# Pairwise dot-product kernel in raw Bass: trimmed matmul operands, a one-time PSUM clear, and per-unit stores of the last units

A Trainium2 kernel in raw Bass, reviewed for correctness before it was run.

## The reference

~~~python
import numpy as np
import jax
import jax.numpy as jnp
def _softmax(x, axis=-1):
    return jax.nn.softmax(x, axis=axis)
def _gelu(x):
    return jax.nn.gelu(x, approximate=True)
def _silu(x):
    return jax.nn.silu(x)
def _sigmoid(x):
    return jax.nn.sigmoid(x)
def _layernorm(x, axis=-1, eps=1e-5):
    m = jnp.mean(x, axis=axis, keepdims=True)
    v = jnp.var(x, axis=axis, keepdims=True)
    return (x - m) / jnp.sqrt(v + eps)
def _scatter_add(tgt, idx, src, axis=0):
    return tgt.at[idx].add(src)
def _segment_sum(src, seg, n):
    return jax.ops.segment_sum(src, seg, n)
kernel_name = 'mk_rec_standalone_d1_rec_687f8a'
def setup_inputs(seed: int = 0):
    np.random.seed(seed)
    _w = jnp.asarray
    def _rec_inputs():
        import jax
        import jax.numpy as jnp
        _rk = jax.random.key(seed)
        r_x = 1.50771e-05 + 1.00003 * jax.random.normal(jax.random.fold_in(_rk, 1), (16384, 32, 128), jnp.float32)
        return r_x
    r_x = _rec_inputs()
    def _L0_rec_setup():
        import jax, jax.numpy as jnp
        import numpy as np
        N_FEATS = 32
        EMBED_D = 128
        BATCH = 16384
        SELF_INTERACTION = False
        key = jax.random.key(seed)
        x = jax.random.normal(key, (BATCH, N_FEATS, EMBED_D), dtype=jnp.float32)
        return {'x': x}
    _L0_rec_all = _L0_rec_setup()
    _L0_rec_in = {k: v for k, v in _L0_rec_all.items() if k in ()}
    del _L0_rec_all
    return {
        "r_x": r_x,
    }
def reference(r_x):
    import jax
    import jax.numpy as jnp
    def _L0_rec_ref(x):
        import jax, jax.numpy as jnp
        import numpy as np
        N_FEATS = 32
        EMBED_D = 128
        BATCH = 16384
        SELF_INTERACTION = False
        B, N, D = x.shape
        dot = jnp.einsum('bnd,bmd->bnm', x, x)
        k = 0 if SELF_INTERACTION else 1
        iu, ju = jnp.triu_indices(N, k=k)
        flat = dot[:, iu, ju]
        return flat
    y = _L0_rec_ref(r_x)
    return y
_drawn_inputs = setup_inputs
def setup_inputs(seed=0):
    import zlib
    import numpy as np
    out = dict(_drawn_inputs(seed))
    spreads = {}
    factors = {}
    for name, (base, spread) in spreads.items():
        noise = np.random.default_rng([zlib.crc32(name.encode()), seed]).standard_normal(out[name].shape)
        drawn = base * np.exp(spread * noise) if base else spread * noise
        out[name] = jnp.asarray(drawn.astype(out[name].dtype))
    for name, factor in factors.items():
        out[name] = (out[name] * factor).astype(out[name].dtype)
    return out
~~~

## The kernel before

This version passed the check below.

~~~python
import concourse.bass as bass
from concourse import mybir
from contextlib import ExitStack
BATCH, FEATS, DIM = 16384, 32, 128
PARTITIONS = 128
PAIRS = FEATS * (FEATS - 1) // 2
ROWS = FEATS - 1
ABOVE = FEATS - 1
SAMPLES_PER_TILE = PARTITIONS // FEATS
TILE_COLS = SAMPLES_PER_TILE * FEATS
TILES_PER_UNIT = 16
SPLIT = 4
PLAIN = TILES_PER_UNIT - SPLIT
TILES_PER_BANK = 2
UNIT_COLS = TILES_PER_UNIT * TILE_COLS
SAMPLES_PER_UNIT = TILES_PER_UNIT * SAMPLES_PER_TILE
UNITS = BATCH // SAMPLES_PER_UNIT
RING = 8
HALVES = 2
FIRST_PARTS = 4
UNITS_PER_GROUP = 16
GROUPS = UNITS // UNITS_PER_GROUP
PACKS = 2
TURN = PACKS * UNITS_PER_GROUP
TILES_PER_GROUP = UNITS_PER_GROUP * TILES_PER_UNIT
GROUP_SIZE = PAIRS * SAMPLES_PER_TILE * TILES_PER_GROUP
WHOLE_UNITS = 4
WHOLE_TILES = WHOLE_UNITS * TILES_PER_UNIT
LAST_TILES = TILES_PER_GROUP - WHOLE_TILES
OUT_SIZE = PAIRS * (BATCH - WHOLE_TILES * SAMPLES_PER_TILE)
def row_start(i):
    return sum(FEATS - 1 - r for r in range(i))
def pairwise_dots_kernel(nc: bass.Bass, x_t: bass.AP, out: bass.AP, whole_out: bass.AP):
    fp32, fp32r, bf16 = mybir.dt.float32, mybir.dt.float32r, mybir.dt.bfloat16
    ALU = mybir.AluOpType
    ctx = ExitStack()
    with ctx:
        def sem(name):
            return ctx.enter_context(nc.semaphore(name))
        def sbuf(name, shape, dtype=fp32):
            return ctx.enter_context(nc.sbuf_tensor(name, shape, dtype))
        def psum(name, shape):
            return ctx.enter_context(nc.psum_tensor(name, shape, fp32))
        x = sbuf("x", [DIM, RING, UNIT_COLS])
        parts = sbuf("parts", [DIM, HALVES, SPLIT, 2, TILE_COLS], fp32r)
        lows = sbuf("lows", [DIM, HALVES, SPLIT, TILE_COLS], bf16)
        plain = psum("plain", [PARTITIONS, HALVES, PLAIN * TILE_COLS])
        split = psum("split", [PARTITIONS, SPLIT, 2, TILE_COLS])
        blocks = sbuf("blocks", [PARTITIONS, HALVES, 2, SPLIT, FEATS])
        turned = sbuf("turned", [PARTITIONS, HALVES, SPLIT, FEATS])
        partial = sbuf("partial", [PARTITIONS, HALVES, SPLIT, FEATS])
        packed = sbuf("packed", [PARTITIONS, PACKS, ABOVE, TILES_PER_GROUP])
        whole = sbuf("whole", [PARTITIONS, ABOVE, WHOLE_TILES])
        x_loaded = [sem(f"x_loaded{b}") for b in range(RING)]
        first_loaded = [sem(f"first_loaded{n}") for n in range(FIRST_PARTS)]
        high_ready = sem("high_ready")
        low_ready = sem("low_ready")
        lows_ready = sem("lows_ready")
        plain_ready = sem("plain_ready")
        split_ready = sem("split_ready")
        act_copied = sem("act_copied")
        dve_copied = sem("dve_copied")
        split_copied = sem("split_copied")
        terms_ready = sem("terms_ready")
        split_packed = sem("split_packed")
        stored = [sem(f"stored{b}") for b in range(PACKS)]
        sp_stored = sem("sp_stored")
        whole_stored = sem("whole_stored")
        block = ctx.enter_context(nc.Block())
        def products(pe, turn, first):
            for b in range(RING):
                unit = turn * RING + b
                half = b % HALVES
                if not (first and b == 0):
                    pe.wait_ge(x_loaded[b], (turn + (b != 0)) * 16)
                if not first or b >= HALVES:
                    pe.wait_ge(act_copied, unit - HALVES + 1)
                    pe.wait_ge(dve_copied, unit - HALVES + 1)
                for t in range(PLAIN):
                    if first and b == 0 and t % (TILES_PER_UNIT // FIRST_PARTS) == 0:
                        pe.wait_ge(first_loaded[t // (TILES_PER_UNIT // FIRST_PARTS)], 16)
                    cols = slice(t * TILE_COLS, (t + 1) * TILE_COLS)
                    last = nc.tensor.matmul(
                        plain[:, half, cols].rearrange("p (s j) -> p s j", j=FEATS)[:, :, 1:],
                        x[:, b, cols], x[:, b, cols].rearrange("p (s j) -> p s j", j=FEATS)[:, :, 1:],
                        start=True, stop=True)
                last.then_inc(plain_ready, 1)
                pe.wait_ge(low_ready, unit + 1)
                pe.wait_ge(lows_ready, unit + 1)
                if not first or b >= 1:
                    pe.wait_ge(split_copied, unit)
                for t in range(SPLIT):
                    nc.tensor.matmul(split[:, t, :, :], parts[:, half, t, 0, :], parts[:, half, t, :, :],
                                     start=t % TILES_PER_BANK == 0, stop=False, skip_group_check=True)
                for t in range(SPLIT):
                    last = nc.tensor.matmul(split[:, t, 0, :], lows[:, half, t, :], lows[:, half, t, :],
                                            start=False, stop=True, skip_group_check=True)
                last.then_inc(split_ready, 1)
        @block.tensor
        def _(pe):
            products(pe, 0, True)
            with pe.Fori(1, UNITS // RING) as turn:
                products(pe, turn, False)
        def place(rows, k, last):
            group, n = divmod(k, UNITS_PER_GROUP)
            if last and k >= TURN - WHOLE_UNITS:
                n -= UNITS_PER_GROUP - WHOLE_UNITS
                return whole[rows, :, n * TILES_PER_UNIT:(n + 1) * TILES_PER_UNIT]
            return packed[rows, group, :, n * TILES_PER_UNIT:(n + 1) * TILES_PER_UNIT]
        def pack_plain(copy, samples, k, last_turn):
            for s in samples:
                rows = slice(s * FEATS, (s + 1) * FEATS)
                own = plain[rows, k % HALVES, :].rearrange("p (t s j) -> p s j t", s=SAMPLES_PER_TILE, j=FEATS)
                last = copy(place(rows, k, last_turn)[:, :, 0:PLAIN], own[:, s, 1:, :])
            return last
        def wait_for_pack(eng, turn, k, first):
            if k % UNITS_PER_GROUP == 0 and not first:
                eng.wait_ge(stored[k // UNITS_PER_GROUP], turn * ROWS * 16)
        split_cols = slice(PLAIN * TILE_COLS, UNIT_COLS)
        ACT_SAMPLES, DVE_SAMPLES = (0,), (1, 2, 3)
        def high_parts(act, turn, k, first):
            unit = turn * TURN + k
            b = k % RING
            if first and k == 0:
                act.wait_ge(first_loaded[FIRST_PARTS - 1], 16)
            else:
                act.wait_ge(x_loaded[b], (turn * (TURN // RING) + k // RING + (b != 0)) * 16)
            if not first or k >= HALVES:
                act.wait_ge(split_ready, unit - HALVES + 1)
            nc.scalar.copy(parts[:, k % HALVES, :, 0, :],
                           x[:, b, split_cols].rearrange("p (t c) -> p t c", c=TILE_COLS)).then_inc(high_ready, 1)
        def low_copies(act, turn, k):
            act.wait_ge(low_ready, turn * TURN + k + 1)
            nc.scalar.copy(lows[:, k % HALVES, :, :],
                           parts[:, k % HALVES, :, 1, :].bitcast(fp32)).then_inc(lows_ready, 1)
        def act_turn(act, turn, first, last):
            for k in range(TURN):
                unit = turn * TURN + k
                if not (last and k == TURN - 1):
                    high_parts(act, turn, k + 1, first)
                wait_for_pack(act, turn, k, first)
                act.wait_ge(plain_ready, unit + 1)
                pack_plain(nc.scalar.copy, ACT_SAMPLES, k, last).then_inc(act_copied, 1)
                act.wait_ge(split_ready, unit + 1)
                if not first or k >= HALVES:
                    act.wait_ge(split_packed, unit - HALVES + 1)
                for s in range(SAMPLES_PER_TILE):
                    rows = slice(s * FEATS, (s + 1) * FEATS)
                    own = split[rows, :, :, s * FEATS:(s + 1) * FEATS].rearrange("p t m j -> p m t j")
                    copied = nc.scalar.copy(blocks[rows, k % HALVES, :, :, :], own)
                copied.then_inc(split_copied, 1)
                if not (last and k == TURN - 1):
                    low_copies(act, turn, k + 1)
        @block.scalar
        def _(act):
            high_parts(act, 0, 0, True)
            low_copies(act, 0, 0)
            act_turn(act, 0, True, False)
            with act.Fori(1, UNITS // TURN - 1) as turn:
                act_turn(act, turn, False, False)
            act_turn(act, UNITS // TURN - 1, False, True)
            act.wait_ge(act_copied, UNITS)
            act.wait_ge(split_packed, UNITS)
            act.dma_start(whole_out, whole[:, :, :]).then_inc(whole_stored, 16)
            act.wait_ge(whole_stored, 16)
        def low_parts(dve, turn, k):
            dve.wait_ge(high_ready, turn * TURN + k + 1)
            xs = x[:, k % RING, split_cols].rearrange("p (t c) -> p t c", c=TILE_COLS)
            nc.vector.tensor_tensor(parts[:, k % HALVES, :, 1, :], xs, parts[:, k % HALVES, :, 0, :].bitcast(fp32),
                                    ALU.subtract).then_inc(low_ready, 1)
        def dve_turn(dve, turn, first, last):
            for k in range(TURN):
                unit = turn * TURN + k
                half = k % HALVES
                if not (last and k == TURN - 1):
                    low_parts(dve, turn, k + 1)
                wait_for_pack(dve, turn, k, first)
                dve.wait_ge(plain_ready, unit + 1)
                pack_plain(nc.vector.tensor_copy, DVE_SAMPLES, k, last).then_inc(dve_copied, 1)
                dve.wait_ge(split_copied, unit + 1)
                nc.vector.transpose(turned[:, half, :, :], blocks[:, half, 1, :, :]).then_inc(terms_ready, 1)
                nc.vector.tensor_tensor(partial[:, half, :, :], blocks[:, half, 0, :, :], blocks[:, half, 1, :, :],
                                        ALU.add).then_inc(terms_ready, 1)
                dve.wait_ge(terms_ready, 2 * unit + 2)
                nc.vector.tensor_tensor(place(slice(0, PARTITIONS), k, last)[:, :, PLAIN:],
                                        partial[:, half, :, 1:].rearrange("p t j -> p j t"),
                                        turned[:, half, :, 1:].rearrange("p t j -> p j t"),
                                        ALU.add).then_inc(split_packed, 1)
        @block.vector
        def _(dve):
            low_parts(dve, 0, 0)
            dve_turn(dve, 0, True, False)
            with dve.Fori(1, UNITS // TURN - 1) as turn:
                dve_turn(dve, turn, False, False)
            dve_turn(dve, UNITS // TURN - 1, False, True)
        def store_row(eng, group, buffer, i, tiles):
            n = FEATS - 1 - i
            start = group * GROUP_SIZE + SAMPLES_PER_TILE * tiles * row_start(i)
            row = out[bass.ds(start, SAMPLES_PER_TILE * n * tiles)].rearrange("(s j t) -> s j t", j=n, t=tiles)
            scores = packed[i:PARTITIONS:FEATS, buffer, i:, 0:tiles]
            if tiles == TILES_PER_GROUP:
                return eng.dma_start(row.rearrange("s j t -> s (j t)"), scores.rearrange("s j t -> s (j t)"))
            return eng.dma_start(row, scores)
        def wait_packed(eng, units):
            eng.wait_ge(act_copied, units)
            eng.wait_ge(split_packed, units)
        LAST, LAST_BUFFER = GROUPS - 1, (GROUPS - 1) % PACKS
        SP_ROWS = [i for i in range(ROWS) if i % 5 < 3]
        POOL_ROWS = [i for i in range(ROWS) if i % 5 >= 3]
        @block.sync
        def _(sp):
            for n in range(FIRST_PARTS):
                part = slice(n * UNIT_COLS // FIRST_PARTS, (n + 1) * UNIT_COLS // FIRST_PARTS)
                sp.dma_start(x[:, 0, part], x_t[0, :, part]).then_inc(first_loaded[n], 16)
            for b in range(1, RING):
                sp.dma_start(x[:, b, :], x_t[b]).then_inc(x_loaded[b], 16)
            with sp.Fori(1, UNITS // RING) as turn:
                for b in range(RING):
                    sp.wait_ge(split_ready, (turn - 1) * RING + b + 1)
                    sp.dma_start(x[:, b, :], x_t[turn * RING + b]).then_inc(x_loaded[b], 16)
            wait_packed(sp, UNITS - WHOLE_UNITS)
            for i in SP_ROWS:
                store_row(sp, LAST, LAST_BUFFER, i, LAST_TILES).then_inc(sp_stored, 16)
            sp.wait_ge(sp_stored, 16 * len(SP_ROWS))
        @block.gpsimd
        def _(pool):
            def store_group(group, buffer):
                wait_packed(pool, (group + 1) * UNITS_PER_GROUP)
                for i in range(ROWS):
                    store_row(pool, group, buffer, i, TILES_PER_GROUP).then_inc(stored[buffer], 16)
            with pool.Fori(0, GROUPS // PACKS - 1) as turn:
                for buffer in range(PACKS):
                    store_group(turn * PACKS + buffer, buffer)
            store_group(LAST - 1, 1 - LAST_BUFFER)
            wait_packed(pool, UNITS - WHOLE_UNITS)
            for i in POOL_ROWS:
                store_row(pool, LAST, LAST_BUFFER, i, LAST_TILES).then_inc(stored[LAST_BUFFER], 16)
            pool.wait_ge(stored[1 - LAST_BUFFER], GROUPS // PACKS * ROWS * 16)
            pool.wait_ge(stored[LAST_BUFFER], ((GROUPS // PACKS - 1) * ROWS + len(POOL_ROWS)) * 16)
def kernel(r_x):
    import numpy as np
    import concourse.bacc as bacc
    from concourse.bass_utils import run_bass_kernel_spmd
    fp32 = mybir.dt.float32
    nc = bacc.Bacc("TRN2", target_bir_lowering=False, num_devices=1)
    x_t = np.ascontiguousarray(np.asarray(r_x).reshape(UNITS, SAMPLES_PER_UNIT * FEATS, DIM).transpose(0, 2, 1))
    x_dram = nc.dram_tensor("x_t", x_t.shape, fp32, kind="ExternalInput").ap()
    out_dram = nc.dram_tensor("dots", (OUT_SIZE,), fp32, kind="ExternalOutput").ap()
    whole_dram = nc.dram_tensor("whole_dots", (PARTITIONS, ABOVE, WHOLE_TILES), fp32, kind="ExternalOutput").ap()
    pairwise_dots_kernel(nc, x_dram, out_dram, whole_dram)
    got = run_bass_kernel_spmd(nc, [{"x_t": x_t}], core_ids=[0]).results[0]
    rows, whole = got["dots"], got["whole_dots"].reshape(SAMPLES_PER_TILE, FEATS, ABOVE, WHOLE_TILES)
    dots = np.empty((BATCH // SAMPLES_PER_TILE, SAMPLES_PER_TILE, PAIRS), rows.dtype)
    by_rows = (GROUPS - 1) * TILES_PER_GROUP + LAST_TILES
    for i in range(ROWS):
        n = FEATS - 1 - i
        pairs = slice(row_start(i), row_start(i) + n)
        for first in range(0, by_rows, TILES_PER_GROUP):
            tiles = min(TILES_PER_GROUP, by_rows - first)
            start = first * SAMPLES_PER_TILE * PAIRS + SAMPLES_PER_TILE * tiles * row_start(i)
            row = rows[start:start + SAMPLES_PER_TILE * n * tiles].reshape(SAMPLES_PER_TILE, n, tiles)
            dots[first:first + tiles, :, pairs] = row.transpose(2, 0, 1)
        dots[by_rows:, :, pairs] = whole[:, i, i:, :].transpose(2, 0, 1)
    return dots.reshape(BATCH, PAIRS)
~~~

## The change

The change drops work whose results are never read. Plain matmuls load 127 stationary columns because feature 31 of the last sample starts no pair, and the low-by-low products skip column 0 of each sample. A single memset gives the now unwritten PSUM row a defined value. At the tail, the Scalar engine takes two samples of the last unit, and the last four units get a per-unit layout so that the sync queue can store each one as soon as it is packed.

~~~diff
--- before.py
+++ after.py
@@ -5,8 +5,9 @@
 PARTITIONS = 128
 PAIRS = FEATS * (FEATS - 1) // 2
 ROWS = FEATS - 1
 ABOVE = FEATS - 1
+USED = PARTITIONS - 1
 SAMPLES_PER_TILE = PARTITIONS // FEATS
 TILE_COLS = SAMPLES_PER_TILE * FEATS
 TILES_PER_UNIT = 16
 SPLIT = 4
@@ -49,11 +50,12 @@
         blocks = sbuf("blocks", [PARTITIONS, HALVES, 2, SPLIT, FEATS])
         turned = sbuf("turned", [PARTITIONS, HALVES, SPLIT, FEATS])
         partial = sbuf("partial", [PARTITIONS, HALVES, SPLIT, FEATS])
         packed = sbuf("packed", [PARTITIONS, PACKS, ABOVE, TILES_PER_GROUP])
-        whole = sbuf("whole", [PARTITIONS, ABOVE, WHOLE_TILES])
+        whole = sbuf("whole", [PARTITIONS, WHOLE_UNITS, ABOVE, TILES_PER_UNIT])
         x_loaded = [sem(f"x_loaded{b}") for b in range(RING)]
         first_loaded = [sem(f"first_loaded{n}") for n in range(FIRST_PARTS)]
+        plain_cleared = sem("plain_cleared")
         high_ready = sem("high_ready")
         low_ready = sem("low_ready")
         lows_ready = sem("lows_ready")
         plain_ready = sem("plain_ready")
@@ -64,9 +66,9 @@
         terms_ready = sem("terms_ready")
         split_packed = sem("split_packed")
         stored = [sem(f"stored{b}") for b in range(PACKS)]
         sp_stored = sem("sp_stored")
-        whole_stored = sem("whole_stored")
+        whole_stored = [sem(f"whole_stored{n}") for n in range(WHOLE_UNITS)]
         block = ctx.enter_context(nc.Block())
         def products(pe, turn, first):
             for b in range(RING):
                 unit = turn * RING + b
@@ -80,10 +82,11 @@
                     if first and b == 0 and t % (TILES_PER_UNIT // FIRST_PARTS) == 0:
                         pe.wait_ge(first_loaded[t // (TILES_PER_UNIT // FIRST_PARTS)], 16)
                     cols = slice(t * TILE_COLS, (t + 1) * TILE_COLS)
                     last = nc.tensor.matmul(
-                        plain[:, half, cols].rearrange("p (s j) -> p s j", j=FEATS)[:, :, 1:],
-                        x[:, b, cols], x[:, b, cols].rearrange("p (s j) -> p s j", j=FEATS)[:, :, 1:],
+                        plain[0:USED, half, cols].rearrange("p (s j) -> p s j", j=FEATS)[:, :, 1:],
+                        x[:, b, t * TILE_COLS:t * TILE_COLS + USED],
+                        x[:, b, cols].rearrange("p (s j) -> p s j", j=FEATS)[:, :, 1:],
                         start=True, stop=True)
                 last.then_inc(plain_ready, 1)
                 pe.wait_ge(low_ready, unit + 1)
                 pe.wait_ge(lows_ready, unit + 1)
@@ -92,21 +95,23 @@
                 for t in range(SPLIT):
                     nc.tensor.matmul(split[:, t, :, :], parts[:, half, t, 0, :], parts[:, half, t, :, :],
                                      start=t % TILES_PER_BANK == 0, stop=False, skip_group_check=True)
                 for t in range(SPLIT):
-                    last = nc.tensor.matmul(split[:, t, 0, :], lows[:, half, t, :], lows[:, half, t, :],
-                                            start=False, stop=True, skip_group_check=True)
+                    last = nc.tensor.matmul(
+                        split[:, t, 0, :].rearrange("p (s j) -> p s j", j=FEATS)[:, :, 1:],
+                        lows[:, half, t, :], lows[:, half, t, :].rearrange("p (s j) -> p s j", j=FEATS)[:, :, 1:],
+                        start=False, stop=True, skip_group_check=True)
                 last.then_inc(split_ready, 1)
         @block.tensor
         def _(pe):
+            pe.wait_ge(plain_cleared, 1)
             products(pe, 0, True)
             with pe.Fori(1, UNITS // RING) as turn:
                 products(pe, turn, False)
         def place(rows, k, last):
             group, n = divmod(k, UNITS_PER_GROUP)
             if last and k >= TURN - WHOLE_UNITS:
-                n -= UNITS_PER_GROUP - WHOLE_UNITS
-                return whole[rows, :, n * TILES_PER_UNIT:(n + 1) * TILES_PER_UNIT]
+                return whole[rows, n - (UNITS_PER_GROUP - WHOLE_UNITS), :, :]
             return packed[rows, group, :, n * TILES_PER_UNIT:(n + 1) * TILES_PER_UNIT]
         def pack_plain(copy, samples, k, last_turn):
             for s in samples:
                 rows = slice(s * FEATS, (s + 1) * FEATS)
@@ -116,9 +121,10 @@
         def wait_for_pack(eng, turn, k, first):
             if k % UNITS_PER_GROUP == 0 and not first:
                 eng.wait_ge(stored[k // UNITS_PER_GROUP], turn * ROWS * 16)
         split_cols = slice(PLAIN * TILE_COLS, UNIT_COLS)
-        ACT_SAMPLES, DVE_SAMPLES = (0,), (1, 2, 3)
+        def act_share(k, last):
+            return 2 if last and k == TURN - 1 else 1
         def high_parts(act, turn, k, first):
             unit = turn * TURN + k
             b = k % RING
             if first and k == 0:
@@ -139,9 +145,9 @@
                 if not (last and k == TURN - 1):
                     high_parts(act, turn, k + 1, first)
                 wait_for_pack(act, turn, k, first)
                 act.wait_ge(plain_ready, unit + 1)
-                pack_plain(nc.scalar.copy, ACT_SAMPLES, k, last).then_inc(act_copied, 1)
+                pack_plain(nc.scalar.copy, range(act_share(k, last)), k, last).then_inc(act_copied, 1)
                 act.wait_ge(split_ready, unit + 1)
                 if not first or k >= HALVES:
                     act.wait_ge(split_packed, unit - HALVES + 1)
                 for s in range(SAMPLES_PER_TILE):
@@ -158,12 +164,8 @@
             act_turn(act, 0, True, False)
             with act.Fori(1, UNITS // TURN - 1) as turn:
                 act_turn(act, turn, False, False)
             act_turn(act, UNITS // TURN - 1, False, True)
-            act.wait_ge(act_copied, UNITS)
-            act.wait_ge(split_packed, UNITS)
-            act.dma_start(whole_out, whole[:, :, :]).then_inc(whole_stored, 16)
-            act.wait_ge(whole_stored, 16)
         def low_parts(dve, turn, k):
             dve.wait_ge(high_ready, turn * TURN + k + 1)
             xs = x[:, k % RING, split_cols].rearrange("p (t c) -> p t c", c=TILE_COLS)
             nc.vector.tensor_tensor(parts[:, k % HALVES, :, 1, :], xs, parts[:, k % HALVES, :, 0, :].bitcast(fp32),
@@ -175,9 +177,10 @@
                 if not (last and k == TURN - 1):
                     low_parts(dve, turn, k + 1)
                 wait_for_pack(dve, turn, k, first)
                 dve.wait_ge(plain_ready, unit + 1)
-                pack_plain(nc.vector.tensor_copy, DVE_SAMPLES, k, last).then_inc(dve_copied, 1)
+                pack_plain(nc.vector.tensor_copy, range(act_share(k, last), SAMPLES_PER_TILE), k,
+                           last).then_inc(dve_copied, 1)
                 dve.wait_ge(split_copied, unit + 1)
                 nc.vector.transpose(turned[:, half, :, :], blocks[:, half, 1, :, :]).then_inc(terms_ready, 1)
                 nc.vector.tensor_tensor(partial[:, half, :, :], blocks[:, half, 0, :, :], blocks[:, half, 1, :, :],
                                         ALU.add).then_inc(terms_ready, 1)
@@ -187,8 +190,9 @@
                                         turned[:, half, :, 1:].rearrange("p t j -> p j t"),
                                         ALU.add).then_inc(split_packed, 1)
         @block.vector
         def _(dve):
+            nc.vector.memset(plain[PARTITIONS - FEATS:PARTITIONS, :, :], 0.0).then_inc(plain_cleared, 1)
             low_parts(dve, 0, 0)
             dve_turn(dve, 0, True, False)
             with dve.Fori(1, UNITS // TURN - 1) as turn:
                 dve_turn(dve, turn, False, False)
@@ -220,9 +224,14 @@
                     sp.dma_start(x[:, b, :], x_t[turn * RING + b]).then_inc(x_loaded[b], 16)
             wait_packed(sp, UNITS - WHOLE_UNITS)
             for i in SP_ROWS:
                 store_row(sp, LAST, LAST_BUFFER, i, LAST_TILES).then_inc(sp_stored, 16)
+            for n in range(WHOLE_UNITS):
+                wait_packed(sp, UNITS - WHOLE_UNITS + n + 1)
+                sp.dma_start(whole_out[n], whole[:, n, :, :]).then_inc(whole_stored[n], 16)
             sp.wait_ge(sp_stored, 16 * len(SP_ROWS))
+            for n in range(WHOLE_UNITS):
+                sp.wait_ge(whole_stored[n], 16)
         @block.gpsimd
         def _(pool):
             def store_group(group, buffer):
                 wait_packed(pool, (group + 1) * UNITS_PER_GROUP)
@@ -245,12 +254,13 @@
     nc = bacc.Bacc("TRN2", target_bir_lowering=False, num_devices=1)
     x_t = np.ascontiguousarray(np.asarray(r_x).reshape(UNITS, SAMPLES_PER_UNIT * FEATS, DIM).transpose(0, 2, 1))
     x_dram = nc.dram_tensor("x_t", x_t.shape, fp32, kind="ExternalInput").ap()
     out_dram = nc.dram_tensor("dots", (OUT_SIZE,), fp32, kind="ExternalOutput").ap()
-    whole_dram = nc.dram_tensor("whole_dots", (PARTITIONS, ABOVE, WHOLE_TILES), fp32, kind="ExternalOutput").ap()
+    whole_dram = nc.dram_tensor("whole_dots", (WHOLE_UNITS, PARTITIONS, ABOVE, TILES_PER_UNIT), fp32, kind="ExternalOutput").ap()
     pairwise_dots_kernel(nc, x_dram, out_dram, whole_dram)
     got = run_bass_kernel_spmd(nc, [{"x_t": x_t}], core_ids=[0]).results[0]
-    rows, whole = got["dots"], got["whole_dots"].reshape(SAMPLES_PER_TILE, FEATS, ABOVE, WHOLE_TILES)
+    rows = got["dots"]
+    whole = got["whole_dots"].reshape(WHOLE_UNITS, SAMPLES_PER_TILE, FEATS, ABOVE, TILES_PER_UNIT)
     dots = np.empty((BATCH // SAMPLES_PER_TILE, SAMPLES_PER_TILE, PAIRS), rows.dtype)
     by_rows = (GROUPS - 1) * TILES_PER_GROUP + LAST_TILES
     for i in range(ROWS):
         n = FEATS - 1 - i
@@ -259,6 +269,6 @@
             tiles = min(TILES_PER_GROUP, by_rows - first)
             start = first * SAMPLES_PER_TILE * PAIRS + SAMPLES_PER_TILE * tiles * row_start(i)
             row = rows[start:start + SAMPLES_PER_TILE * n * tiles].reshape(SAMPLES_PER_TILE, n, tiles)
             dots[first:first + tiles, :, pairs] = row.transpose(2, 0, 1)
-        dots[by_rows:, :, pairs] = whole[:, i, i:, :].transpose(2, 0, 1)
+        dots[by_rows:, :, pairs] = whole[:, :, i, i:, :].transpose(0, 3, 1, 2).reshape(-1, SAMPLES_PER_TILE, n)
     return dots.reshape(BATCH, PAIRS)
~~~

## The check

The check is the build for the chip, then a run in the instruction-level simulator with its race detector on. The run must end, and the outputs must be finite and agree with the reference within bounds. The ways it can end:

A. it passes
B. a data race: two accesses to the same memory (SBUF, PSUM or DRAM) that nothing orders, a PSUM bank conflict among them
C. a semaphore race: a wait that different increments can meet, or an increment or clear that is not ordered with a wait and can change what the wait sees
D. deadlock or hang: instructions wait on each other for ever, whether the build finds the cycle, the simulator stops, or the run times out
E. NaN or inf turns up in an output or on the way
F. wrong values: finite, but they differ from the reference by more than the check allows
G. a read of memory that was never written or still holds another tile's data, or an access out of bounds
H. the build refuses the kernel: no space, an operand or instruction that the hardware rules do not allow, or a check of the builder such as low-precision accumulation
I. the chip stops the program with an error

## The review, before the run

**PSUM row 127 of `plain`.** The matmuls now write `plain[0:USED, half, cols]`, which is partitions 0 to 126. The Vector engine still copies rows 96:128 for sample 3, so row 127 is read without a matmul ever writing it.

`nc.vector.memset(plain[PARTITIONS - FEATS:PARTITIONS, :, :], 0.0)` covers partitions 96 to 127, both halves and all 1536 columns of each half. No column is left as NaN.

A matmul with `start=True` clears written-bits over its bank and quadrants but leaves data alone (the Trainium skill, "PSUM — Partial Sum Buffer"). The zeros therefore survive all 256 units. The earlier version already read tile 0 of a bank after tile 1's start had cleared its bits.

**Order of the memset.** It increments `plain_cleared`, and the PE waits `plain_cleared >= 1` before its first product. The Vector read of row 127 waits on `plain_ready`, which the PE increments only after that wait. The same-engine write and read are therefore ordered through the PE. One increment meets one wait outside any loop, and the memset waits on nothing, so no cycle forms.

**Split accumulation.** The high matmul writes 256 columns for each t, with start on t = 0 and t = 2. Two tiles of 1 KiB fill a bank, so t = 1 and t = 3 overwrite where bits are clear. The low-by-low matmul then adds with `start=False` on columns 1: of each sample, where the bits are set.

Column 0 keeps high-by-high only. It is finite, gets copied into `blocks`, and is dropped by `partial[:, half, :, 1:]`. The transposed term comes from `split[:, t, 1, :]`, which is unchanged.

Column 0 no longer sees a `stop=True`. The same was already true of `split[:, t, 1, :]`, and `skip_group_check=True` is set. This is the place that deserves the least trust, together with the 127-column fp32 stationary operand. No rule in the pages refuses either.

**PSUM space and engines.** `plain` takes 6 banks (3 per half) and `split` takes 2, so all 8 are full as before. In the last unit the Scalar engine reads rows 0:64 and the Vector engine rows 64:128, which are disjoint quadrants. `act_copied` and `dve_copied` still rise once per unit, on the last copy of each.

**`whole` and its stores.** For k = 28..31, n is 12..15, so `n - (UNITS_PER_GROUP - WHOLE_UNITS)` is 0..3. The slice `whole[rows, n', :, :]` is [rows, 31, 16]. The plain copy fills t 0:12 and the split add fills 12:16.

The sync engine calls `wait_packed(sp, UNITS - WHOLE_UNITS + n + 1)`, giving 253, 254, 255 and 256. Both counters end at 256.

`split_packed` comes from the Vector engine after its plain copies of the same unit, so it covers them. Each `whole` slot is written once and read by one DMA. Each DMA has its own `whole_stored[n]`, waited to 16 at the end. The sync engine has issued every load before it reaches these waits, so they cannot starve the producers.

**Shapes.** `whole_out[n]` is [128, 31, 16], matching the source. Stationary 127 columns and moving 4 × 31 = 124 give an output of [127, 4, 31]. The bf16 moving slice starts 2 bytes in, which is element aligned. The memset has 3072 elements per partition and starts at partition 96.

**Host side.** `whole[:, :, i, i:, :]` is (4, 4, n, 16). Transposing (0, 3, 1, 2) and reshaping gives (64, 4, n) in unit-then-tile order. `by_rows` is 15·256 + 192 = 4032, which leaves 64 tiles of 4096. Row 31 of each sample is never taken, so the zeros do not reach the result.

**Unchanged and safe.** The `x` ring release on `split_ready`, `stored` counts, `packed` reuse, `parts`/`lows` double buffering and SBUF size are as before (`whole` is still 7936 bytes per partition). No use of the removed `ACT_SAMPLES` or `DVE_SAMPLES` remains.

Chances: A 0.90, B 0.02, C 0.01, D 0.01, E 0.01, F 0.01, G 0.01, H 0.03, I 0.00.

Forecast: A

## The result

The version passed the check.

## Why

The version passed, so each risky place held in the simulator. What follows is why, from the code.

**Row 127 of `plain`.** The matmuls now write `plain[0:USED, half, cols]`, partitions 0 to 126, but the Vector engine still copies rows 96 to 127 for sample 3. The line `nc.vector.memset(plain[PARTITIONS - FEATS:PARTITIONS, :, :], 0.0)` gives row 127 a value in both halves. Without it, row 127 would still hold the simulator's NaN. `store_row` never takes that row, since its `i` stops at 30, but the stores of `whole` send all 128 partitions. Clearing only half 0 would leave the same fault in odd units.

One clear serves all 256 units. Every plain matmul has `start=True`, which clears written-bits and not data, and none of them writes row 127.

**Order of the clear.** The memset covers a quadrant that the matmuls also write, in all six banks of `plain`. `pe.wait_ge(plain_cleared, 1)` precedes every product. Without that wait, memset and matmul would touch the same bank and quadrant unordered, and the zeros could land on finished products. The Vector read of row 127 follows `plain_ready`, which the PE raises only after the wait. The memset itself waits on nothing, so no cycle arises.

**What could be trimmed.** Row 127 is feature 31 of sample 3 as the first of a pair, and no pair starts there. Feature 31 stays in the moving operand, whose columns are not cut to 127. Cutting them would lose every pair (i, 31) of sample 3 in the plain tiles.

The low products skip column 0, and the final add reads `partial[:, half, :, 1:]`, so that column is dropped. The high-by-low term in `split[:, t, 1, :]` keeps its column 0. It has to: after the transpose, that column supplies row 0, which every pair (0, j) needs. Column 0 of `split[:, t, 0, :]` still gets a finite high-by-high value.

**Accumulation.** `start=t % TILES_PER_BANK == 0` clears the written-bits of each `split` bank once per unit, at t = 0 and t = 2. The low products come after all four high products with `start=False`, and they add only where those wrote. A start on a low product would have cleared the bits of its whole bank and lost partial sums.

**Stores of `whole`.** For k = 28 to 31 the slot index is 0 to 3. The sync engine waits for 253, 254, 255 and 256 on `act_copied` and `split_packed`, and both end at 256. Leaving out the `+ 1` would let a store read a unit not yet packed. The loads have all been issued by then, so these waits starve nobody. Each `whole_stored[n]` is waited to 16.

**Host.** `whole[:, :, i, i:, :]` has axes unit, sample, column, tile. Transposing by (0, 3, 1, 2) puts unit and tile first, which gives 64 tiles after the 4032 stored by rows. Another order would give finite but misplaced values.

**What is not settled.** The earlier version's pass supports the unchanged rings, counts and `packed` reuse. No run with the memset, its wait or the `+ 1` left out is shown, so the slips above are not run. The pass says nothing about speed.

## On a chip

No run on a chip is shown. That row 127 keeps its zeros there rests on the Trainium skill's "PSUM — Partial Sum Buffer", which reports from trn2 that `first_mm` clears only bits and that a matmul leaves the data of a quadrant's inactive partitions untouched. The stores of `whole` wait on `split_packed` and not on `dve_copied`, so on a chip they rely on the Vector copies finishing before that later Vector instruction, as the code before the change already did.

## The review in hindsight

The review was right. The deciding step was to set the memset's extent against the row the matmuls had stopped writing: "partitions 96 to 127, both halves and all 1536 columns of each half". It then closed the order through `plain_cleared` and `plain_ready`. With the counts 253 to 256 and the host axes worked out in numbers, the new paths were covered.

One step was thinner than the rest. "`split_packed` comes from the Vector engine after its plain copies of the same unit, so it covers them" takes completion order within the engine as given and quotes no line. The earlier version's `wait_packed` leaned on the same order and passed, which would have been the better support.

The review also called the transposed term "unchanged" without saying why its column 0 must stay. That was enough for the verdict, but it left out the reason the trim stops where it does.

## What to carry to other kernels

When a matmul is narrowed, list every later read of the old extent and find who gives the dropped rows or columns a value. Where a single memset is to fill them, check that no later instruction writes them (a start clears written-bits and not data), and that the memset is ordered before the reads and before the first matmul on the same bank and quadrant. When a term is transposed later, check the trimmed index on both axes, because a column unused in one term can be a needed row in another. When one final store becomes several, work out each wait value and compare the last with the final count.
